# A change to a kernel

A Trainium2 kernel in raw Bass. Each change is traced through the code before it is run; then its result is given, and at the end why.

## The inputs

The reference program's inputs, by name, type and shape:

~~~text
x: float32 [32, 64, 1024]
itok_B_0_15: int32 [32]
itok_B_3_7: int32 [32]
L0_cond_weights: float32 [16, 64, 64]
L0_ffn_weight: float32 [1024, 1024]
L0_ffn_lora_A: float32 [8, 1024, 16]
L0_ffn_lora_B: float32 [8, 16, 1024]
L0_ffn_gw1: float32 [32, 1024]
L0_ffn_gb1: float32 [32]
L0_ffn_ln_gamma: float32 [32]
L0_ffn_ln_beta: float32 [32]
L0_ffn_gw2: float32 [8, 32]
L0_ffn_gb2: float32 [8]
L1_cond_weight: float32 [8, 1024, 1024]
L1_ffn_w_gate: float32 [2752, 1024]
L1_ffn_w_up: float32 [2752, 1024]
L1_ffn_w_down: float32 [1024, 2752]
~~~

## The kernel

This version passes the check below. Parts that the changes do not touch are left out, as marked.

~~~python
from contextlib import ExitStack
import concourse.bass as bass
from concourse import mybir
F32 = mybir.dt.float32
F16 = mybir.dt.float16
I8 = mybir.dt.int8
I32 = mybir.dt.int32
U8 = mybir.dt.uint8
I16 = mybir.dt.int16
ALU = mybir.AluOpType
ACT = mybir.ActivationFunctionType
X = mybir.AxisListType.X
ds = bass.ds
P = 128
NB, SEQ, D = 32, 64, 1024
NTOK = NB * SEQ
NT = NTOK // P
KC = D // P
H = D // 2
E, R, GH = 8, 16, 32
ER = E * R
CAPACITY = 3 * NTOK // E
NADP = 8
NSLOT = (NB + NADP) // 2
INNER = 2752
IC = (INNER + P - 1) // P
LAST = INNER - (IC - 1) * P
GRP = 512
HALF = GRP // 2
NP = IC // 2
NG = NTOK // GRP
TPG = GRP // P
READ_DUMMY, WRITE_DUMMY, SECOND_DUMMY = NB, NB + 2, NB + 3
ACT_COLS = (NB + 4) * SEQ
ACT_SCALE = 2.0 ** 4
WGT_SCALE = 2.0 ** 10
PROD = ACT_SCALE * WGT_SCALE
INTER_SCALE = 2.0 ** 4
ROUND = 1.5 * 2.0 ** 23 + 15360.0
BITS = 15360.0
LN_EPS = 1e-5
Q_EPS = 1e-5
NPIECE_G = 16
PIECE_G = INNER * D // P // NPIECE_G
NPIECE = 12
PIECE = -(-INNER * D // P // NPIECE)
F_PERM, F_COND, F_READ, F_WRITE, F_SECOND, F_RANK, F_ADP, F_CUM, F_USED = 0, 32, 64, 84, 104, 124, 144, 152, 160
NFIELD = 161
GATE_STEPS = ((1, 0, 0, True), (3, 3, 2, True), (4, 4, 1, True), (5, 5, 3, True),
              (2, 1, 0, False), (6, 2, 2, False), (0, 6, 3, False))
STEPS = ((1, 0, 0, True), (3, 3, 2, True), (4, 4, 1, True), (5, 5, 3, True),
         (0, 1, 0, False), (6, 2, 2, False), (2, 6, 3, False))
def build_program(nc, x, adapter_id, cond_id, cond_w, w0, lora_a, lora_b, gw1, gb1, ln_g, ln_b, gw2, gb2,
                  w1, w_gate, w_up, w_down, out):
    ctx = ExitStack()
    with ctx:
        def sb(name, shape, dt):
            return ctx.enter_context(nc.sbuf_tensor(name, shape, dt))
        def sem(name):
            return ctx.enter_context(nc.semaphore(name))
        w1s_dram = nc.dram_tensor("w1s_scratch", [NADP, KC, P, 2 * D], F16, kind="Internal").ap()
        x1_dram = nc.dram_tensor("x1_scratch", [NTOK, D], F32, kind="Internal").ap()
        wa_dram = nc.dram_tensor("wa_scratch", [NP, P, 2, 7 * H], F16, kind="Internal").ap()
        wb_dram = nc.dram_tensor("wb_scratch", [7, P, NP, H], F16, kind="Internal").ap()
        act_t = sb("act_t", [P, 2, KC, ACT_COLS], F16)
        region_q = sb("region_q", [P, 66 * 1024], U8)
        region_w = sb("region_w", [P, 80 * 1024], U8)
        def view(region, kb, dims, dt):
            n = 1
            for d in dims:
                n *= d
            at = int(kb * 1024)
            size = {F32: 4, I32: 4, F16: 2}[dt]
            v = region[:, at:at + n * size].bitcast(dt)
            names = "abcd"[:len(dims)]
            if len(dims) == 1:
                return v
            return v.rearrange(f"p ({' '.join(names)}) -> p {' '.join(names)}", **dict(zip(names, dims)))
        w_nat = [view(region_q, 4 * i, [D], F32) for i in range(4)]
        w_split = [view(region_q, 16 + 4 * i, [2, D], F16) for i in range(4)]
        x_nat = [view(region_q, 32 + 4 * i, [D], F32) for i in range(2)]
        x1_nat = [view(region_q, 40 + 4 * i, [D], F32) for i in range(2)]
        mix_nat = [x_nat[0], x_nat[1], view(region_q, 48, [D], F32), view(region_q, 52, [D], F32)]
        gw1_nat = x1_nat[0]
        tmpw_t = view(region_q, 48, [2, NTOK], F16)
        lora_a_nat = view(region_q, 56, [KC, E, R], F32)
        lora_b_nat = x1_nat[1]
        lb = view(region_q, 60, [2, D], F16)
        gate_prod = view(region_q, 16, [NT // 2, E, GH], F32)
        w0_t = view(region_w, 0, [KC, 2, KC, P], F16)
        cond_bd = view(region_w, 32, [NT, P], F32)
        tmp = view(region_w, 40, [NT, ER + GH], F32)
        ag = view(region_w, 50, [2, KC, ER + GH], F16)
        tmpw = view(region_w, 64, [NT, E, R], F32)
        w1_t = region_w[:, 0:64 * 1024].bitcast(F16).rearrange("p (b s k o) -> p b s k o", b=2, s=2, k=KC)
        z_nat = [view(region_q, 58 + 4 * i, [D], F32) for i in range(2)]
        stat_in = [view(region_w, 64, [2, PIECE], F32), view(region_q, 0, [2, PIECE], F32)]
        stat_gate = [view(region_w, 64 + 8 * i, [PIECE_G], F32) for i in range(2)]
# ... lines 99 to 114 left out
        ident = sb("ident", [P, P], F32)
# ... lines 116 to 152 left out
        pair = [ctx.enter_context(nc.psum_tensor(f"pair{i}", [P, D], F32)) for i in range(4)]
        def q_bank(ic, kind):
            return bank16((6, 7, 6 if isinstance(ic, int) and ic < 2 else 4)[kind])
        ix_ps = pair[0]
        def bank16(i):
            return pair[i // 2][:, (i % 2) * H:(i % 2 + 1) * H].bitcast(F16)
# ... lines 159 to 188 left out
        tmpw_ready = sem("tmpw_ready")
        gate_std = sem("gate_std")
        gate_exp = sem("gate_exp")
        counted = sem("counted")
        tmpw_transposed = sem("tmpw_transposed")
        tmpw_high = sem("tmpw_high")
        tmpw_low = sem("tmpw_low")
        acc_released = sem("acc_released")
        main_done = sem("main_done")
        x1_transposed = sem("x1_transposed")
        x1_high = sem("x1_high")
        x1_low = sem("x1_low")
        x1_stored = [sem(f"x1_stored{i}") for i in range(2)]
        w1_loaded = sem("w1_loaded")
        stat_loaded = [sem(f"stat_loaded{i}") for i in range(2)]
        stat_done = sem("stat_done")
        gate_loaded = [sem(f"gate_loaded{i}") for i in range(2)]
        gate_summed = sem("gate_summed")
        stat_summed = sem("stat_summed")
# ... lines 208 to 215 left out
        z_low = sem("z_low")
# ... lines 217 to 264 left out
        def loop(eng, start, end):
            return nc.Fori(start, end, engines=bass.OrderedEngineSet([eng.engine]), hint_back_edge=True)
        def wait_if(eng, sem, n):
            if not isinstance(n, int) or n > 0:
                eng.wait_ge(sem, n)
        def at(a, i):
            if isinstance(i, int):
                return a[:, i]
            names = "bcd"[:len(a.shape) - 2]
            return a[:, ds(i, 1)].rearrange(f"p x {' '.join(names)} -> p (x {names[0]}) {' '.join(names[1:])}")
        def chunked(a):
            return a.rearrange("p (k c) -> p k c", k=KC)
        def field(eng, at, i, hi, least=0):
            return eng.value_load(ixi[0:1, ds(at + i, 1)], min_val=least, max_val=hi)
        wd_view = w_down.rearrange("(t p) i -> p t i", p=P)
        def load_q(eng, p, h, n, last=False):
            rows, cols = ((IC - 1) * P, LAST) if last else ((p + h * NP) * P, P)
            for kind, src in enumerate((w_gate, w_up)):
                if not isinstance(p, int) or n >= 2:
                    eng.wait_ge(q_turned[kind], n - 1)
                eng.dma_start((wq_gate, wq_up)[kind][h][0:cols, :], src[ds(rows, cols), :])\
                   .then_inc(wq_loaded[2 * kind + h], 16)
            if not isinstance(p, int) or n >= 1:
                eng.wait_ge(q_turned[2], n)
            eng.dma_start(wq_down.rearrange("p (t i) -> p t i", t=KC)[:, :, 0:cols],
                          wd_view[:, :, ds((p + h * NP - 1) * P + P, cols)]).then_inc(wq_loaded[4], 16)
        def store_wa(eng, p, h, n):
            eng.wait_ge(wa_ready, n + 1)
            eng.dma_start(wa_dram[ds(p, 1), :, h].rearrange("a p n -> (a p) n"),
                          wa[h][:, 1:8, :].rearrange("p a b -> p (a b)")).then_inc(wa_stored[h], 16)
        def store_wb(eng, p):
            eng.wait_ge(wb_ready, p + 1)
            eng.dma_start(wb_dram[:, :, ds(p, 1), :].rearrange("o p a d -> p o (a d)"), wd[:, 0:7, :])\
               .then_inc(wb_stored, 16)
        def bank(s, i):
            return pair[2 * s + i // 2][:, (i % 2) * H:(i % 2 + 1) * H]
        NPREP0 = KC
        W0_PAIR = (3, 1, 0, 2)
        INDEX_ALL = 7
        FIRST_OPTIONAL = NSLOT - 3
        def prep_slot(r1):
            return r1 % 2 if r1 < KC else r1 % 4
        def loads(t, q):
            return 16 * (2 + (KC // 2 if q < 2 else 0) + t - 1)
        def stores(t, q):
            return 16 * ((KC // 2 if q < 2 else 0) + t - 2)
        block = ctx.enter_context(nc.Block())
        @block.sync
        def _(sp):
            def load_w(rows, r, slot):
                if isinstance(r, int) and r < NPREP0:
                    wait_if(sp, w_transposed, r - 3)
                else:
                    sp.wait_ge(w_low, r - 3)
                sp.dma_start(w_nat[slot], rows).then_inc(w_loaded[slot], 16)
            def load_pair(dst, done, t):
                b0 = field(sp, F_PERM, 2 * t, NB - 1)
                b1 = field(sp, F_PERM, 2 * t + 1, NB - 1)
                sp.dma_start(dst[0:SEQ, :], x_rows[ds(b0 * SEQ, SEQ), :]).then_inc(done, 16)
                sp.dma_start(dst[SEQ:P, :], x_rows[ds(b1 * SEQ, SEQ), :]).then_inc(done, 16)
            def load_mix(t, slot):
                wait_if(sp, y_done, t - 3)
                load_pair(mix_nat[slot], mix_loaded[slot], t)
            gate_flat = w_gate.rearrange("a b -> (a b)").rearrange("(p n) -> p n", p=P)
            def load_gate(p, s):
                wait_if(sp, gate_summed, p - 1)
                sp.dma_start(stat_gate[s], gate_flat[:, ds(p * PIECE_G, PIECE_G)]).then_inc(gate_loaded[s], 16)
# ... lines 332 to 350 left out
            for dst, src in ((g1b[:, :], gb1), (lng[:, :], ln_g), (lnb[:, :], ln_b),
                             (g2w, gw2.rearrange("e h -> (e h)")), (g2b[:, :], gb2)):
                sp.dma_start(dst, src.partition_broadcast(P)).then_inc(small_loaded, 16)
            sp.wait_ge(index_ready, INDEX_ALL)
            row_0 = field(sp, F_ADP, 0, NADP - 1) * D
# ... lines 356 to 362 left out
                    load_mix(4 * i + c, c)
                    if c % 2 == 1:
                        load_w(w1_rows[ds(row_0 + 2 * i * P + c // 2 * P, P), :], NPREP0 + 2 * i + c // 2 + 2, c // 2)
                    if c < 2:
                        load_gate(2 * i + c, c)
            for t in range(2):
                sp.wait_ge(y_done, NT)
                load_pair(x_nat[t], x_loaded[t], t)
            sp.wait_ge(w_low, NPREP0 + KC)
            def layer0(i, pieces):
                for s in range(2):
                    t = 2 * i + s
                    used = field(sp, F_USED, 0, NADP)
                    row_i = field(sp, F_ADP, i, NADP - 1) * D
                    with sp.If(used > i):
                        for q in range(4):
                            load_w(w1_rows[ds(row_i + (4 * s + q) * P, P), :], NPREP0 + 4 * t + q, q)
                    sp.wait_ge(acc_released, t - 1)
                    load_pair(x_nat[s], x_loaded[s], t)
                    if pieces:
                        load_gate(t, s)
            with sp.Fori(1, NT // 4) as i:
                layer0(i, False)
            with sp.Fori(NT // 4, NT // 2) as i:
                layer0(i, True)
            def load_rank(r):
                for s in range(2):
                    sp.dma_start_transpose(w1_t[:, (r + 1) % 2, s],
                                           w1s_dram[r].rearrange("o p n -> (o p) n")[:, s * D:(s + 1) * D])\
                      .then_inc(w1_loaded, 16)
            sp.wait_ge(tmpw_low, 2)
            for s in range(2):
                sp.wait_ge(w_stored[s], 16 * KC // 2)
            load_rank(0)
            sp.wait_ge(main_done, NT)
            used = field(sp, F_USED, 0, NADP)
            for r in range(1, NADP):
                before = field(sp, F_CUM, r - 2, NSLOT, least=1) if r >= 2 else None
                with sp.If(used > r):
                    for s in range(4):
# ... lines 403 to 420 left out
            def load_products(q, o):
                wait_if(sp, step_done, q - 1)
                sp.dma_start(ring_b[(q + 1) % 2], wb_dram[o]).then_inc(step_loaded[(q + 1) % 2], 16)
            def load_unit(q, u, s):
                sp.wait_ge(step_done, q - 1)
                sp.dma_start(ring[s], wa_dram[ds(u, 1)].rearrange("a p h n -> (a p) (h n)"))\
                  .then_inc(step_loaded[s], 16)
            def load_res(g):
                for tt in range(TPG):
                    if tt == 0:
                        sp.wait_ge(inter_low, NP * (g + 1))
                    wait_if(sp, out_stored[tt], 32 * g)
                    sp.dma_start(res[tt], x1_dram[(TPG * g + tt) * P:(TPG * g + tt + 1) * P, :])\
                      .then_inc(res_loaded[tt], 16)
            def store_out(g, tt, done, n):
                m = TPG * g + tt
                b0 = field(sp, F_PERM, 2 * m, NB - 1)
                b1 = field(sp, F_PERM, 2 * m + 1, NB - 1)
                sp.wait_ge(done, n)
                sp.dma_start(out_rows[ds(b0 * SEQ, SEQ), :], res[tt][0:SEQ, :]).then_inc(out_stored[tt], 16)
                sp.dma_start(out_rows[ds(b1 * SEQ, SEQ), :], res[tt][SEQ:P, :]).then_inc(out_stored[tt], 16)
# ... lines 442 to 477 left out
        def _(pool):
            pool.iota(iota_i[:, :], pattern=[[1, NB]], base=0, channel_multiplier=0).then_inc(consts_ready, 1)
            pool.iota(part_i[:, :], pattern=[[0, 1]], base=0, channel_multiplier=1).then_inc(consts_ready, 1)
            pool.memset(ones[:, :], 1.0).then_inc(consts_ready, 1)
            pool.memset(ident[:, :], 0.0).then_inc(consts_ready, 1)
            pool.memset(ident16[:, :], 0.0).then_inc(consts_ready, 1)
            pool.wait_ge(consts_ready, 5)
# ... lines 485 to 488 left out
            def load_cond(t, slot):
                c0 = field(pool, F_COND, 2 * t, 15)
                c1 = field(pool, F_COND, 2 * t + 1, 15)
                wait_if(pool, cond_loaded[slot], 8 * (t - slot))
                pool.dma_start(at(cond_bd[0:SEQ], t)[:, 0:SEQ], cond_rows[ds(c0 * SEQ, SEQ), :])\
                    .then_inc(cond_loaded[slot], 16)
                pool.dma_start(at(cond_bd[SEQ:P], t)[:, SEQ:P], cond_rows[ds(c1 * SEQ, SEQ), :])\
                    .then_inc(cond_loaded[slot], 16)
# ... lines 497 to 500 left out
            with pool.Fori(1, 4) as i:
                for c in range(4):
                    load_cond(4 * i + c, c)
            pool.memset(act_t[:, :, :, NTOK:ACT_COLS], 0.0).then_inc(consts_ready, 1)
            def turn_b(p):
                pool.wait_ge(q_out[2], 2 * p + 2)
                pool.tensor_tensor(wd[:, 3], wd[:, 7], wd[:, 0], ALU.subtract).then_inc(wb_step, 1)
                pool.tensor_tensor(wd[:, 5], wd[:, 2], wd[:, 7], ALU.subtract).then_inc(wb_step, 1)
                pool.wait_ge(wb_step, 3 * p + 2)
                pool.tensor_tensor(wd[:, 4], wd[:, 5], wd[:, 0], ALU.add).then_inc(wb_step, 1)
                pool.wait_ge(wb_step, 3 * p + 3)
                pool.tensor_tensor(wd[:, 6], wd[:, 1], wd[:, 4], ALU.subtract).then_inc(wb_ready, 1)
            def low_inter(g, u, s):
                pool.wait_ge(inter_high, g * NP + u + 1)
                pool.tensor_tensor(at(iop[:, 1], u), st[s][:, 0:7], at(iop[:, 0], u), ALU.subtract)\
                    .then_inc(inter_low, 1)
# ... lines 517 to 528 left out
        def _(pe):
            def transpose8(dst, src, idn):
                for k in range(KC):
                    mm = pe.transpose(dst[:, k * P:(k + 1) * P], src[:, k * P:(k + 1) * P], idn[:, :])
                return mm
            def prep(r, slot, loads, p, free):
                pe.wait_ge(w_loaded[slot], loads)
                wait_if(pe, w_low, free)
                transpose8(pair[p], w_nat[slot], ident).then_inc(w_transposed, 1)
            def ix_sum(dst, lhs, rhs):
                return pe.matmul(dst, lhs, rhs, start=True, stop=True)
            def prep_w0(r):
                if r == 2:
                    pe.wait_ge(index_ready, INDEX_ALL)
                if r == 3:
                    pe.wait_ge(ag_low, 1)
                prep(r, r % 4, 16 * (r // 4 + 1), W0_PAIR[r % 4], r - 3)
# ... lines 546 to 571 left out
            def mix(t, slot, s, loads):
                pe.wait_ge(mix_loaded[slot], loads)
                pe.wait_ge(cond_loaded[slot], loads)
                wait_if(pe, y_low, t - 1)
                for k in range(KC):
                    mm = pe.matmul(pair[s][:, k * P:(k + 1) * P], mix_nat[slot][:, k * P:(k + 1) * P],
                                   at(cond_bd, t), start=True, stop=True)
                mm.then_inc(y_done, 1)
            def gate(t, s):
                pe.wait_ge(y_low, t + 1)
                wait_if(pe, tmp_copied, t - 1)
                dst = pair[2][:, s * H:s * H + ER + GH]
                n = 0
                for k in range(KC):
                    for a, b in ((0, 0), (0, 1), (1, 0)):
                        mm = pe.matmul(dst, act_t[:, a, k, ds(t * P, P)], ag[:, b, k, :],
                                       start=(n == 0), stop=(n == 3 * KC - 1))
                        n += 1
                mm.then_inc(tmp_done, 1)
# ... lines 591 to 601 left out
            def main(t, s, q):
                if q == 0:
                    wait_if(pe, acc_released, t - 1)
                for k in (2 * q, 2 * q + 1):
                    for a, b in ((0, 0), (0, 1), (1, 0)):
                        for h in range(2):
                            pe.matmul(pair[s][:, h * H:(h + 1) * H], act_t[:, a, k, ds(t * P, P)],
                                      w0_t[:, 4 * h:4 * h + 4, b, k, :],
                                      start=(k == 0 and a + b == 0), stop=False)
            def lora(t, s):
                for a, b in ((0, 0), (0, 1), (1, 0)):
                    for h in range(2):
                        mm = pe.matmul(pair[s][:, h * H:(h + 1) * H], tmpw_t[:, a, ds(t * P, P)],
                                       lb[:, b, h * H:(h + 1) * H], start=False, stop=(a == 1))
                mm.then_inc(main_done, 1)
            def turn_x1(t, s):
                pe.wait_ge(acc_released, t + 1)
                wait_if(pe, x1_low, t)
                transpose8(pair[2], x1_nat[s], ident).then_inc(x1_transposed, 1)
            pe.wait_ge(y_low, NT)
            for t in range(2):
                for q in range(4):
                    main(t, t, q)
            pe.wait_ge(count_ready, 1)
            pe.matmul(pair[3][:, 0:2 * E], ones[:, :], cnt[:, :, :].rearrange("p a b -> p (a b)"),
                      start=True, stop=True).then_inc(counted, 1)
            pe.wait_ge(tmpw_ready, 1)
            pe.wait_ge(tmp_copied, NT)
            for t in range(NT):
                mm = pe.transpose(pair[2 + t // 8][:, (t % 8) * P:(t % 8 + 1) * P],
                                  tmpw[:, t, :, :].rearrange("p a b -> p (a b)"), ident[:, :])
                if t % 8 == 7:
                    mm.then_inc(tmpw_transposed, 1)
            pe.wait_ge(tmpw_low, 2)
            lora(0, 0)
            lora(1, 1)
            turn_x1(0, 0)
            def layer0(i):
                for s in range(2):
                    t = 2 * i + s
                    main(t, s, 0)
                    turn_x1(t - 1, 1 - s)
                    for q in range(1, 4):
                        main(t, s, q)
                    lora(t, s)
            with loop(pe, 1, NT // 2) as i:
                layer0(i)
            def linear(k, s):
                rank = field(pe, F_RANK, k, NADP - 1)
                at = field(pe, F_READ, k, NB * SEQ)
                if isinstance(k, int) and k == 0:
                    pe.wait_ge(x1_low, 2)
                    pe.wait_ge(acc_released, NT)
                pe.wait_ge(w1_loaded, rank * 32 + 32)
                wait_if(pe, z_copied_a, k - 1)
                wait_if(pe, z_copied_v, k - 1)
                buf = (rank + 1) % 2
                n = 0
                for c in range(KC):
                    for a, b in ((0, 0), (0, 1), (1, 0)):
                        for h in range(2):
                            mm = pe.matmul(pair[s][:, h * H:(h + 1) * H], act_t[:, a, c, ds(at, P)],
                                           w1_t[:, ds(buf, 1), b, c, h * H:(h + 1) * H].rearrange("p x o -> p (x o)"),
                                           start=(n == 0), stop=(n == 3 * KC - 1))
                        n += 1
                mm.then_inc(z_done, 1)
            def linear_t(k, s):
                pe.wait_ge(z_copied_a, k + 1)
                pe.wait_ge(z_copied_v, k + 1)
                pe.wait_ge(x1_low, NT) if isinstance(k, int) and k == 0 else wait_if(pe, z_low, k)
                transpose8(pair[2], z_nat[s], ident).then_inc(z_transposed, 1)
            pe.wait_ge(consts_ready, 9)
            def layer1(i):
                linear(2 * i + 1, 1)
                linear_t(2 * i, 0)
                linear(2 * i + 2, 0)
                linear_t(2 * i + 1, 1)
            linear(0, 0)
            turn_x1(NT - 1, 1)
            linear(1, 1)
            linear_t(0, 0)
            pe.wait_ge(x1_low, NT)
            linear(2, 0)
            linear_t(1, 1)
            with loop(pe, 1, NSLOT // 2 - 4) as i:
                layer1(i)
            def halves(a):
                return a.bitcast(F16).rearrange("p (k c two) -> p k c two", k=KC, two=2)[:, :, :, 0]
            def turn_q(n, h, kinds=(0, 1, 2)):
                for kind in kinds:
                    pe.wait_ge(rounded[kind], n + 1)
                    if isinstance(n, int) and n < 2 and kind == 2:
                        pe.wait_ge(q_out[0], n + 1)
                    elif isinstance(n, int) and 0 < n <= 2 and kind == 0:
# ... lines 696 to 703 left out
            def linear_opt(k, s):
                pairs = field(pe, F_CUM, NADP - 1, NSLOT)
                with pe.If(pairs > k):
                    linear(k, s)
                with pe.If(pairs <= k):
                    pe.wait_ge(z_copied_a, k - 1)
                    pe.wait_ge(z_copied_v, k - 1)
                    pe.transpose(pair[s][:, 0:P], ident[:, :], ident[:, :]).then_inc(z_done, 1)
            def linear_t_opt(k, s):
                pairs = field(pe, F_CUM, NADP - 1, NSLOT)
                with pe.If(pairs > k):
                    linear_t(k, s)
                with pe.If(pairs <= k):
                    pe.wait_ge(z_copied_a, k + 1)
                    pe.wait_ge(z_copied_v, k + 1)
                    pe.wait_ge(z_low, k)
                    pe.transpose(pair[2][:, 0:P], ident[:, :], ident[:, :]).then_inc(z_transposed, 1)
            k = FIRST_OPTIONAL
            linear(k - 4, 1)
# ... lines 723 to 742 left out
            def gate_up(n, s):
                pe.wait_ge(q_out[0], n + 1)
                pe.wait_ge(q_out[1], n + 1)
                wait_if(pe, prod_done, n - 1)
                for dst, first in ((pair[0], 2), (pair[1], 0)):
                    for k in range(KC):
                        for a in range(2):
                            mm = pe.matmul(dst[:, s * H:(s + 1) * H],
                                           wa[s][:, first + k // 4, (k % 4) * P:(k % 4 + 1) * P],
                                           act_t[:, a, k, 0:GRP],
                                           start=(k == 0 and a == 0), stop=(k == KC - 1 and a == 1))
                mm.then_inc(gu_done, 1)
            def token_op(g, o, k):
                if o < 3:
                    at_g, quarter = g, (0, 2, 3)[o]
                else:
                    at_g, quarter = g - 1, o - 3
                c = at_g * GRP + quarter % 2 * HALF
                return [act_t[:, a, quarter // 2 * 4 + k, c:c + HALF] for a in range(2)]
            def unit(g, i, s):
# ... lines 763 to 770 left out
                for j in range(7):
# ... lines 772 to 778 left out
                    for h in (1, 0):
                        for k in range(KC // 2):
                            moving = token_op(g, o_b, k)
                            for a in range(2):
                                mm = pe.matmul(bank(s_bank, b)[:, (1 - h) * HALF:(2 - h) * HALF],
# ... lines 784 to 787 left out
                                               skip_group_check=True)
                    mm.then_inc(gs_done if j < 6 else step_done, 1)
            def down(g):
                for j in range(7):
# ... lines 792 to 795 left out
                    for part in ((range(0, NP - 1), range(NP - 1, NP)) if j == 0 else (range(NP),)):
                        for tp in range(2):
# ... lines 798 to 822 left out
                            if part[-1] == NP - 1:
                                mm.then_inc(dn_done if tp == 0 else step_done, 1)
            gate_up(0, 0)
            pe.wait_ge(z_low, NSLOT)
            turn_q(2, 0)
            gate_up(1, 1)
# ... lines 829 to 846 left out
        def _(act):
            def high(dst, src, scale):
                return act.activation(dst, src, ACT.Copy, scale=scale)
            ps8 = [p[:, :].rearrange("p (k c) -> p k c", k=KC) for p in pair]
            def high_w0(r):
                act.wait_ge(w_transposed, r + 1)
                high(w0_t[:, r, 0], ps8[W0_PAIR[r % 4]], WGT_SCALE).then_inc(w_high, 1)
            high_w0(0)
            high_w0(1)
# ... lines 856 to 860 left out
            act.wait_ge(lora_loaded, 16 * (KC + 1))
            high(ag[:, 0, :, 0:ER], lora_a_nat.rearrange("p k e r -> p k (e r)"), WGT_SCALE).then_inc(ag_high, 1)
            high(lb[:, 0, :], lora_b_nat, WGT_SCALE).then_inc(ag_high, 1)
            def y_part(t, s):
                act.wait_ge(y_done, t + 1)
                high(act_t[:, 0, :, ds(t * P, P)], ps8[s], ACT_SCALE).then_inc(y_high, 1)
            def tmp_part(t, s):
                act.wait_ge(tmp_done, t + 1)
                high(at(tmp, t),
                     pair[2][:, s * H:s * H + ER + GH], 1.0 / PROD).then_inc(tmp_copied, 1)
            def w_part(r1, slot, before, count):
                act.wait_ge(w_loaded[slot], count)
                wait_if(act, w_stored[slot], before)
                high(w_split[slot][:, 0], w_nat[slot], WGT_SCALE).then_inc(w_high, 1)
            def store_w(r1, slot):
                act.wait_ge(w_low, NPREP0 + r1 + 1)
                act.dma_start(w1s_rows[ds(r1, 1)].rearrange("a p n -> (a p) n"),
                              w_split[slot].rearrange("p s i -> p (s i)")).then_inc(w_stored[slot], 16)
# ... lines 879 to 896 left out
            store_w(KC - 1, 1)
            act.wait_ge(var_ready, 1)
            act.activation(row[:, 2, :], row[:, 1, :], ACT.Sqrt).then_inc(gate_std, 1)
            act.wait_ge(gap_ready, 1)
            act.activation(row[:, 5, :], row[:, 4, :], ACT.Exp).then_inc(gate_exp, 1)
            for i in range(2):
                act.wait_ge(tmpw_transposed, i + 1)
                high(tmpw_t[:, 0, i * D:(i + 1) * D], pair[2 + i][:, :], 1.0).then_inc(tmpw_high, 1)
            def x1_part(t, s):
                act.wait_ge(x1_transposed, t + 1)
                high(act_t[:, 0, :, ds(t * P, P)], ps8[2], ACT_SCALE).then_inc(x1_high, 1)
                act.dma_start(x1_dram[ds(t * P, P), :], x1_nat[s]).then_inc(x1_stored[s], 16)
            def layer0(i):
                for s in range(2):
                    t = 2 * i + s
                    x1_part(t - 1, 1 - s)
                    used = field(act, F_USED, 0, NADP)
                    with act.If(used > i):
                        for q in range(4):
                            w_part(4 * t + q, q, stores(t, q), loads(t, q))
                            if q > 0:
                                store_w(4 * t + q - 1, q - 1)
                        store_w(4 * t + 3, 3)
# ... lines 920 to 925 left out
            def load_piece(p, s, last=False):
                wait_if(act, stat_done, p - 1)
                n = PIECE if not last else INNER * D // P - (NPIECE - 1) * PIECE
                for w in range(2):
                    act.dma_start(stat_in[s][:, w, 0:n], flat[w][:, ds(p * PIECE, n)])\
                       .then_inc(stat_loaded[s], 16)
            def copy_z(k, s):
                act.wait_ge(z_done, k + 1)
                high(z_nat[s][:, 0:H], pair[s][:, 0:H], 1.0 / PROD).then_inc(z_copied_a, 1)
            def high_z(k):
                d0 = field(act, F_WRITE, k, WRITE_DUMMY * SEQ)
                d1 = field(act, F_SECOND, k, SECOND_DUMMY * SEQ)
                act.wait_ge(z_transposed, k + 1)
                high(act_t[:, 0, :, ds(d0, SEQ)], ps8[2][:, :, 0:SEQ], ACT_SCALE)
                high(act_t[:, 0, :, ds(d1, SEQ)], ps8[2][:, :, SEQ:P], ACT_SCALE).then_inc(z_high, 1)
            for s in range(2):
                act.wait_ge(w_stored[s], stores(2, s))
            used = field(act, F_USED, 0, NADP)
            for r in range(1, NADP):
                with act.If(used > r):
                    for s in range(4):
                        act.wait_ge(w_stored[s], stores(2 * r + 2, s))
            load_piece(0, 0)
            load_piece(1, 1)
            copy_z(0, 0)
            def layer1(i, more, last=False):
                copy_z(2 * i + 1, 1)
                high_z(2 * i)
                if more:
                    load_piece(2 * i + 2, 0)
                copy_z(2 * i + 2, 0)
                high_z(2 * i + 1)
                if more:
                    load_piece(2 * i + 3, 1, last)
# ... lines 960 to 964 left out
            def round_q(n, h):
                for kind in (1, 2):
                    act.wait_ge(clipped[kind], n + 1)
                    tile = (wq_gate[h], wq_up[h], wq_down)[kind]
                    act.activation(tile, tile, ACT.Copy, bias=ROUND, scale=inv[:, kind:kind + 1])                       .then_inc(rounded[kind], 1)
            def store_q(n, h, p, kinds=(0, 1, 2)):
                for kind in kinds:
# ... lines 972 to 980 left out
                    else:
                        dst = wd[:, 0:8:7] if h == 0 else wd[:, 1:3]
                    act.activation(dst, src, ACT.Copy, bias=-BITS).then_inc(q_out[kind], 1)
            def scale_gate(n, s):
                act.wait_ge(gu_done, n + 1)
                wait_if(act, prod_done, n - 1)
                act.activation(gate_s[s], pair[0][:, s * H:(s + 1) * H], ACT.Copy, scale=inter_c[:, 0:1])                   .then_inc(gate_scaled, 1)
            def high_inter(g, u, s):
                act.wait_ge(st_ready, g * NP + u + 1)
                act.activation(at(iop[:, 0], u), st[s][:, 0:7], ACT.Copy).then_inc(inter_high, 1)
            def copy_p1(g, u, s):
                base = NP * (g - 1) + u
                act.wait_ge(gs_done, 6 * base + 1)
                wait_if(act, u2_done, base)
                act.activation(p1_s, bank((s + g) % 2, 0), ACT.Copy).then_inc(p1_copied, 1)
            def down(g):
                for tp in range(2):
                    if tp == 0:
                        act.wait_ge(dn_done, 7 * g + 1)
                    else:
                        act.wait_ge(step_done, 18 * g + 1)
                    if g == 0 and tp == 0:
                        for h in range(2):
                            act.wait_ge(wa_stored[h], 16 * NP)
                    if g > 0:
                        act.wait_ge(inter1_done, NP * g)
                    act.activation(dp1[tp], bank((NP + g + tp) % 2, 0), ACT.Copy).then_inc(dp1_copied, 1)
            def high_t(g, k):
                act.wait_ge(t_ready, 4 * g + k + 1)
                act.activation(act_t[:, 0, k::4, g * GRP:(g + 1) * GRP],
                               t32[:, :, :].rearrange("p (q a) c -> p q (a c)", q=2), ACT.Copy).then_inc(t_high, 1)
            def copy_z_opt(k, s):
                pairs = field(act, F_CUM, NADP - 1, NSLOT)
                with act.If(pairs > k):
                    copy_z(k, s)
                with act.If(pairs <= k):
                    act.wait_ge(z_done, k + 1)
                    high(z_nat[s][0:1, 0:1], pair[s][0:1, 0:1], 1.0).then_inc(z_copied_a, 1)
            def high_z_opt(k):
                pairs = field(act, F_CUM, NADP - 1, NSLOT)
                with act.If(pairs > k):
                    high_z(k)
                with act.If(pairs <= k):
                    act.wait_ge(z_transposed, k + 1)
                    high(act_t[0:1, 0, 0, WRITE_DUMMY * SEQ:WRITE_DUMMY * SEQ + 1], pair[2][0:1, 0:1], 1.0)\
                        .then_inc(z_high, 1)
# ... lines 1027 to 1090 left out
        def _(v):
            ps8 = [p[:, :].rearrange("p (k c) -> p k c", k=KC) for p in pair]
            def low(dst, src, scale, hi):
                return v.scalar_tensor_tensor(out=dst, in0=src, scalar=scale, in1=hi,
                                              op0=ALU.mult, op1=ALU.subtract)
            step = [0]
            def then(instruction):
                step[0] += 1
                instruction.then_inc(index_step, 1)
                v.wait_ge(index_step, step[0])
            def compare(dst, row, column, op, scale=None):
                if scale is None:
                    return v.tensor_scalar(dst, row, column, None, op)
                return v.tensor_scalar(dst, row, column, scale, op, ALU.mult)
# ... lines 1105 to 1157 left out
            def low_w0(r):
                v.wait_ge(w_high, r + 1)
                low(w0_t[:, r, 1], ps8[W0_PAIR[r % 4]], WGT_SCALE, w0_t[:, r, 0]).then_inc(w_low, 1)
            low_w0(0)
            low_w0(1)
# ... lines 1163 to 1167 left out
            v.wait_ge(ag_high, 3)
            low(lb[:, 1, :], lora_b_nat, WGT_SCALE, lb[:, 0, :]).then_inc(ag_low, 1)
            low(ag[:, 1, :, 0:ER], lora_a_nat.rearrange("p k e r -> p k (e r)"), WGT_SCALE,
                ag[:, 0, :, 0:ER]).then_inc(ag_low, 1)
            def low_y(t, s):
                v.wait_ge(y_high, t + 1)
                low(act_t[:, 1, :, ds(t * P, P)], ps8[s], ACT_SCALE, act_t[:, 0, :, ds(t * P, P)])\
                    .then_inc(y_low, 1)
            def low_w(r1, slot):
                v.wait_ge(w_high, NPREP0 + r1 + 1)
                low(w_split[slot][:, 1], w_nat[slot], WGT_SCALE, w_split[slot][:, 0]).then_inc(w_low, 1)
            def sum_gate(p, s, loads):
                v.wait_ge(gate_loaded[s], loads)
                v.tensor_reduce(stat_g[:, ds(p, 1)], stat_gate[s], X, ALU.add,
                                apply_absolute_value=True).then_inc(gate_summed, 1)
# ... lines 1183 to 1196 left out
            def gthen(instruction):
                count[0] += 1
                instruction.then_inc(gate_step, 1)
                v.wait_ge(gate_step, count[0])
            def per_channel(a, n=NT):
                return a.unsqueeze(1).broadcast_to([P, n, a.shape[1]])
            def per_token(a, n):
                return a.unsqueeze(2).broadcast_to([P, NT, n])
# ... lines 1205 to 1237 left out
            def choose(top, one):
                gthen(v.tensor_reduce(top, gt, X, ALU.max))
                gthen(v.tensor_tensor(is_top, gt, per_token(top, E), ALU.is_equal))
                gthen(v.scalar_tensor_tensor(out=gl, in0=is_top, scalar=-float(E), in1=per_channel(iota[:, 0:E]),
                                             op0=ALU.mult, op1=ALU.add))
                gthen(v.tensor_reduce(total, gl, X, ALU.min))
                gthen(v.tensor_tensor(one, gl, per_token(total, E), ALU.is_equal))
# ... lines 1245 to 1266 left out
            for i in range(2):
                v.wait_ge(tmpw_high, i + 1)
                low(tmpw_t[:, 1, i * D:(i + 1) * D], pair[2 + i][:, :], 1.0, tmpw_t[:, 0, i * D:(i + 1) * D])\
                    .then_inc(tmpw_low, 1)
            def residual(t, s):
                v.wait_ge(main_done, t + 1)
                v.wait_ge(x_loaded[s], 32 * (t // 2 + 1) if isinstance(t, int) else 16 * t + 32 - 16 * s)
                wait_if(v, x1_stored[s], 8 * (t - s))
                v.scalar_tensor_tensor(out=x1_nat[s], in0=pair[s][:, :], scalar=1.0 / PROD, in1=x_nat[s],
                                       op0=ALU.mult, op1=ALU.add).then_inc(acc_released, 1)
            def low_x1(t):
                v.wait_ge(x1_high, t + 1)
                low(act_t[:, 1, :, ds(t * P, P)], ps8[2], ACT_SCALE, act_t[:, 0, :, ds(t * P, P)])\
                    .then_inc(x1_low, 1)
            residual(0, 0)
            residual(1, 1)
            low_x1(0)
            def layer0(i, pieces):
                for s in range(2):
                    t = 2 * i + s
                    low_x1(t - 1)
                    used = field(v, F_USED, 0, NADP)
                    with v.If(used > i):
                        for q in range(4):
                            low_w(4 * t + q, q)
                    if pieces:
                        sum_gate(t, s, 16 * i + 16)
                    residual(t, s)
            with v.Fori(1, NT // 4) as i:
                layer0(i, False)
            with v.Fori(NT // 4, NT // 2) as i:
                layer0(i, True)
            low_x1(NT - 1)
            v.wait_ge(gate_summed, NPIECE_G)
            v.tensor_reduce(ssum[:, 0:1], stat_g[:, :], X, ALU.add).then_inc(stat_summed, 1)
            def copy_z(k, s):
                v.wait_ge(z_done, k + 1)
                v.tensor_scalar(z_nat[s][:, H:D], pair[s][:, H:D], 1.0 / PROD, None, ALU.mult).then_inc(z_copied_v, 1)
            def low_z(k, last=False):
                d0 = field(v, F_WRITE, k, WRITE_DUMMY * SEQ)
                d1 = field(v, F_SECOND, k, SECOND_DUMMY * SEQ)
                v.wait_ge(z_high, k + 1)
                low(act_t[:, 1, :, ds(d0, SEQ)], ps8[2][:, :, 0:SEQ], ACT_SCALE, act_t[:, 0, :, ds(d0, SEQ)])
                low(act_t[:, 1, :, ds(d1, SEQ)], ps8[2][:, :, SEQ:P], ACT_SCALE, act_t[:, 0, :, ds(d1, SEQ)])\
                    .then_inc(z_low, 1)
            def sum_piece(p, s, loads, last=False):
                n = PIECE if not last else INNER * D // P - (NPIECE - 1) * PIECE
                v.wait_ge(stat_loaded[s], loads)
                v.tensor_reduce(stat[:, :, ds(p, 1)].rearrange("p a b -> p (a b)"), stat_in[s][:, :, 0:n], X, ALU.add,
                                apply_absolute_value=True).then_inc(stat_done, 1)
            def layer1(i, last=False):
                copy_z(2 * i + 1, 1)
                low_z(2 * i)
                sum_piece(2 * i, 0, 32 * i + 32)
                copy_z(2 * i + 2, 0)
                low_z(2 * i + 1)
                sum_piece(2 * i + 1, 1, 32 * i + 32, last)
            copy_z(0, 0)
            with v.Fori(0, NPIECE // 2 - 1) as i:
                layer1(i)
            layer1(NPIECE // 2 - 1, last=True)
            v.wait_ge(stat_done, NPIECE)
            v.tensor_reduce(ssum[:, 1:3], stat[:, :, :], X, ALU.add).then_inc(stat_summed, 1)
            def copy_z_opt(k, s):
                pairs = field(v, F_CUM, NADP - 1, NSLOT)
                with v.If(pairs > k):
                    copy_z(k, s)
                with v.If(pairs <= k):
                    v.wait_ge(z_done, k + 1)
                    v.tensor_copy(z_nat[s][0:1, H:H + 1], pair[s][0:1, H:H + 1]).then_inc(z_copied_v, 1)
            def low_z_opt(k):
                pairs = field(v, F_CUM, NADP - 1, NSLOT)
                with v.If(pairs > k):
                    low_z(k)
                with v.If(pairs <= k):
                    v.wait_ge(z_high, k + 1)
                    v.tensor_copy(act_t[0:1, 1, 0, WRITE_DUMMY * SEQ:WRITE_DUMMY * SEQ + 1], pair[2][0:1, 0:1])\
                     .then_inc(z_low, 1)
            def quantize(n, h, p, last=False):
                for kind, slot, count in ((0, h, p), (1, 2 + h, p), (2, 4, n)):
                    tile = (wq_gate[h], wq_up[h], wq_down)[kind]
                    if last:
                        v.wait_ge(q_turned[kind], n - 1 if kind < 2 else n)
                        rest = chunked(tile)[:, :, LAST:P] if kind == 2 else tile[LAST:P, :]
                        v.memset(rest, 0.0).then_inc(zeroed, 1)
                        v.wait_ge(zeroed, kind + 1)
                    v.wait_ge(wq_loaded[slot], 16 * count + 16)
                    v.tensor_scalar(tile, tile, clip[:, kind:kind + 1], nclip[:, kind:kind + 1], ALU.min, ALU.max)                     .then_inc(clipped[kind], 1)
                v.wait_ge(clipped[0], n + 1)
                v.tensor_scalar(wq_gate[h], wq_gate[h], inv[:, 0:1], ROUND, ALU.mult, ALU.add).then_inc(rounded[0], 1)
            def turn_a(n, h):
                t = wa[h]
                v.wait_ge(q_out[0], n + 1)
                v.wait_ge(q_out[1], n + 1)
                v.tensor_tensor(t[:, 4], t[:, 0], t[:, 1], ALU.add).then_inc(wa_step, 1)
                v.tensor_tensor(t[:, 6], t[:, 2], t[:, 0], ALU.subtract).then_inc(wa_step, 1)
                v.wait_ge(wa_step, 3 * n + 2)
                v.tensor_tensor(t[:, 5], t[:, 4], t[:, 2], ALU.subtract).then_inc(wa_step, 1)
                v.wait_ge(wa_step, 3 * n + 3)
                v.tensor_tensor(t[:, 7], t[:, 3], t[:, 5], ALU.subtract).then_inc(wa_ready, 1)
            def inter_sums(s, steps):
                t = st[s]
                v.tensor_tensor(t[:, 3], t[:, 7], t[:, 2], ALU.add).then_inc(st_step, 1)
                v.tensor_tensor(t[:, 5], t[:, 1], t[:, 7], ALU.subtract).then_inc(st_step, 1)
                v.wait_ge(st_step, steps + 2)
                v.tensor_tensor(t[:, 4], t[:, 3], t[:, 1], ALU.subtract).then_inc(st_step, 1)
                v.wait_ge(st_step, steps + 3)
                v.tensor_tensor(t[:, 6], t[:, 0], t[:, 4], ALU.subtract).then_inc(st_ready, 1)
            def product(n, h, p, s):
                v.wait_ge(gate_scaled, n + 1)
                if h == 0:
                    wait_if(v, inter_low, p - 1)
                dst = st[s][:, 1:8:6] if h == 0 else st[s][:, 0:3:2]
                v.tensor_tensor(dst, pair[1][:, h * H:(h + 1) * H].rearrange("p (a b) -> p a b", a=2),
                                gate_s[h].rearrange("p (a b) -> p a b", a=2), ALU.mult).then_inc(prod_done, 1)
                if h == 1:
                    v.wait_ge(prod_done, n + 1)
                    inter_sums(s, 3 * p)
# ... lines 1385 to 1418 left out
            def turn_t(g, k):
                n = 4 * g + k
                wait_if(v, t_high, n)
                cols = slice((g + 1) * GRP, (g + 2) * GRP)
                v.tensor_tensor(z32, act_t[:, 0, k::4, cols], act_t[:, 1, k::4, cols], ALU.add).then_inc(t_step, 1)
                v.wait_ge(t_step, 4 * n + 1)
                z11, z12, z21, z22 = [z32[:, q, r * HALF:(r + 1) * HALF] for q in range(2) for r in range(2)]
# ... lines 1426 to 1433 left out
                v.tensor_tensor(act_t[:, 1, k::4, own], t32[:, :, :].rearrange("p (q a) c -> p q (a c)", q=2),
                                act_t[:, 0, k::4, own], ALU.subtract).then_inc(t_low, 1)
            def down(g):
                def wait_product(j, tp):
                    if tp == 0:
                        v.wait_ge(dn_done, 7 * g + j + 1)
                    else:
                        v.wait_ge(step_done, 18 * g + j + 1)
                def onto(dst, src):
                    return v.scalar_tensor_tensor(out=dst, in0=src, scalar=out_c[:, 0:1], in1=dst,
                                                  op0=ALU.mult, op1=ALU.add)
# ... lines 1445 to 1537 left out
_INS = ['x', 'itok_B_3_7', 'itok_B_0_15', 'L0_cond_weights', 'L0_ffn_weight', 'L0_ffn_lora_A', 'L0_ffn_lora_B',
        'L0_ffn_gw1', 'L0_ffn_gb1', 'L0_ffn_ln_gamma', 'L0_ffn_ln_beta', 'L0_ffn_gw2', 'L0_ffn_gb2',
        'L1_cond_weight', 'L1_ffn_w_gate', 'L1_ffn_w_up', 'L1_ffn_w_down']
def kernel(**inputs):
# ... lines 1542 to 1547 left out
    for name in _INS:
        a = _np.ascontiguousarray(inputs[name])
        arrays[f"in_{name}"] = a
        args.append(nc.dram_tensor(f"in_{name}", a.shape, _mybir.dt.from_np(a.dtype), kind="ExternalInput").ap())
    args.append(nc.dram_tensor("out", (NB, SEQ, D), F32, kind="ExternalOutput").ap())
# ... lines 1553 to 1556 left out
~~~

## The check

Each version is built for the chip and then run in the instruction-level simulator with its race detector on. The run must end, and the outputs must be finite and agree with the reference within bounds. A version can fail by a data race, a semaphore race, a deadlock, NaN or inf, wrong values, a read of memory that it has not written, or a refusal by the build. The simulator fills memory that was never written with NaN and refuses most reads of bytes that still belong to an earlier tile.

## Change 1, to the kernel above

~~~diff
--- before.py
+++ after.py
@@ -81,6 +81,8 @@
         x_nat = [view(region_q, 32 + 4 * i, [D], F32) for i in range(2)]
         x1_nat = [view(region_q, 40 + 4 * i, [D], F32) for i in range(2)]
         mix_nat = [x_nat[0], x_nat[1], view(region_q, 48, [D], F32), view(region_q, 52, [D], F32)]
+        x1_high16 = [view(region_q, 56, [D], F16), view(region_q, 64, [D], F16)]
+        x1_low16 = [view(region_q, 58, [D], F16), view(region_w, 69.5, [D], F16)]
         gw1_nat = x1_nat[0]
         tmpw_t = view(region_q, 48, [2, NTOK], F16)
         lora_a_nat = view(region_q, 56, [KC, E, R], F32)
@@ -195,7 +197,7 @@
         tmpw_low = sem("tmpw_low")
         acc_released = sem("acc_released")
         main_done = sem("main_done")
-        x1_transposed = sem("x1_transposed")
+        x1_turned = sem("x1_turned")
         x1_high = sem("x1_high")
         x1_low = sem("x1_low")
         x1_stored = [sem(f"x1_stored{i}") for i in range(2)]
@@ -369,6 +371,10 @@
                 sp.wait_ge(y_done, NT)
                 load_pair(x_nat[t], x_loaded[t], t)
             sp.wait_ge(w_low, NPREP0 + KC)
+            def turn_x1(t, s):
+                sp.wait_ge(x1_low, t + 1)
+                for a, src in ((0, x1_high16[s]), (1, x1_low16[s])):
+                    sp.dma_start_transpose(act_t[:, a, :, ds(t * P, P)], src).then_inc(x1_turned, 16)
             def layer0(i, pieces):
                 for s in range(2):
                     t = 2 * i + s
@@ -379,12 +385,15 @@
                             load_w(w1_rows[ds(row_i + (4 * s + q) * P, P), :], NPREP0 + 4 * t + q, q)
                     sp.wait_ge(acc_released, t - 1)
                     load_pair(x_nat[s], x_loaded[s], t)
+                    turn_x1(t - 2, s)
                     if pieces:
                         load_gate(t, s)
             with sp.Fori(1, NT // 4) as i:
                 layer0(i, False)
             with sp.Fori(NT // 4, NT // 2) as i:
                 layer0(i, True)
+            for s in range(2):
+                turn_x1(NT - 2 + s, s)
             def load_rank(r):
                 for s in range(2):
                     sp.dma_start_transpose(w1_t[:, (r + 1) % 2, s],
@@ -614,10 +623,6 @@
                         mm = pe.matmul(pair[s][:, h * H:(h + 1) * H], tmpw_t[:, a, ds(t * P, P)],
                                        lb[:, b, h * H:(h + 1) * H], start=False, stop=(a == 1))
                 mm.then_inc(main_done, 1)
-            def turn_x1(t, s):
-                pe.wait_ge(acc_released, t + 1)
-                wait_if(pe, x1_low, t)
-                transpose8(pair[2], x1_nat[s], ident).then_inc(x1_transposed, 1)
             pe.wait_ge(y_low, NT)
             for t in range(2):
                 for q in range(4):
@@ -635,12 +640,10 @@
             pe.wait_ge(tmpw_low, 2)
             lora(0, 0)
             lora(1, 1)
-            turn_x1(0, 0)
             def layer0(i):
                 for s in range(2):
                     t = 2 * i + s
                     main(t, s, 0)
-                    turn_x1(t - 1, 1 - s)
                     for q in range(1, 4):
                         main(t, s, q)
                     lora(t, s)
@@ -650,7 +653,7 @@
                 rank = field(pe, F_RANK, k, NADP - 1)
                 at = field(pe, F_READ, k, NB * SEQ)
                 if isinstance(k, int) and k == 0:
-                    pe.wait_ge(x1_low, 2)
+                    pe.wait_ge(x1_turned, 64)
                     pe.wait_ge(acc_released, NT)
                 pe.wait_ge(w1_loaded, rank * 32 + 32)
                 wait_if(pe, z_copied_a, k - 1)
@@ -668,7 +671,7 @@
             def linear_t(k, s):
                 pe.wait_ge(z_copied_a, k + 1)
                 pe.wait_ge(z_copied_v, k + 1)
-                pe.wait_ge(x1_low, NT) if isinstance(k, int) and k == 0 else wait_if(pe, z_low, k)
+                pe.wait_ge(x1_turned, 32 * NT) if isinstance(k, int) and k == 0 else wait_if(pe, z_low, k)
                 transpose8(pair[2], z_nat[s], ident).then_inc(z_transposed, 1)
             pe.wait_ge(consts_ready, 9)
             def layer1(i):
@@ -677,10 +680,9 @@
                 linear(2 * i + 2, 0)
                 linear_t(2 * i + 1, 1)
             linear(0, 0)
-            turn_x1(NT - 1, 1)
             linear(1, 1)
             linear_t(0, 0)
-            pe.wait_ge(x1_low, NT)
+            pe.wait_ge(x1_turned, 32 * NT)
             linear(2, 0)
             linear_t(1, 1)
             with loop(pe, 1, NSLOT // 2 - 4) as i:
@@ -903,8 +905,10 @@
                 act.wait_ge(tmpw_transposed, i + 1)
                 high(tmpw_t[:, 0, i * D:(i + 1) * D], pair[2 + i][:, :], 1.0).then_inc(tmpw_high, 1)
             def x1_part(t, s):
-                act.wait_ge(x1_transposed, t + 1)
-                high(act_t[:, 0, :, ds(t * P, P)], ps8[2], ACT_SCALE).then_inc(x1_high, 1)
+                act.wait_ge(acc_released, t + 1)
+                if not isinstance(t, int) or t >= 2:
+                    act.wait_ge(x1_turned, 32 * (t - 1))
+                high(x1_high16[s], x1_nat[s], ACT_SCALE).then_inc(x1_high, 1)
                 act.dma_start(x1_dram[ds(t * P, P), :], x1_nat[s]).then_inc(x1_stored[s], 16)
             def layer0(i):
                 for s in range(2):
@@ -945,6 +949,7 @@
                 with act.If(used > r):
                     for s in range(4):
                         act.wait_ge(w_stored[s], stores(2 * r + 2, s))
+            act.wait_ge(x1_turned, 32 * NT)
             load_piece(0, 0)
             load_piece(1, 1)
             copy_z(0, 0)
@@ -1274,17 +1279,16 @@
                 wait_if(v, x1_stored[s], 8 * (t - s))
                 v.scalar_tensor_tensor(out=x1_nat[s], in0=pair[s][:, :], scalar=1.0 / PROD, in1=x_nat[s],
                                        op0=ALU.mult, op1=ALU.add).then_inc(acc_released, 1)
-            def low_x1(t):
+            def low_x1(t, s):
                 v.wait_ge(x1_high, t + 1)
-                low(act_t[:, 1, :, ds(t * P, P)], ps8[2], ACT_SCALE, act_t[:, 0, :, ds(t * P, P)])\
-                    .then_inc(x1_low, 1)
+                low(x1_low16[s], x1_nat[s], ACT_SCALE, x1_high16[s]).then_inc(x1_low, 1)
             residual(0, 0)
             residual(1, 1)
-            low_x1(0)
+            low_x1(0, 0)
             def layer0(i, pieces):
                 for s in range(2):
                     t = 2 * i + s
-                    low_x1(t - 1)
+                    low_x1(t - 1, 1 - s)
                     used = field(v, F_USED, 0, NADP)
                     with v.If(used > i):
                         for q in range(4):
@@ -1296,7 +1300,7 @@
                 layer0(i, False)
             with v.Fori(NT // 4, NT // 2) as i:
                 layer0(i, True)
-            low_x1(NT - 1)
+            low_x1(NT - 1, 1)
             v.wait_ge(gate_summed, NPIECE_G)
             v.tensor_reduce(ssum[:, 0:1], stat_g[:, :], X, ALU.add).then_inc(stat_summed, 1)
             def copy_z(k, s):
@@ -1321,6 +1325,7 @@
                 copy_z(2 * i + 2, 0)
                 low_z(2 * i + 1)
                 sum_piece(2 * i + 1, 1, 32 * i + 32, last)
+            v.wait_ge(x1_turned, 32 * NT)
             copy_z(0, 0)
             with v.Fori(0, NPIECE // 2 - 1) as i:
                 layer1(i)
~~~

### Trace

1. The hunks, in order.
 - Views: `x1_high16` at region_q 56 and 64 KiB, `x1_low16` at region_q 58 and region_w 69.5 KiB, 2 KiB each.
 - Semaphore `x1_transposed` becomes `x1_turned`.
 - sync: new `turn_x1(t, s)` with two `dma_start_transpose` into `act_t[:, a, :, ds(t * P, P)]`, each +16; called as `turn_x1(t - 2, s)` in `layer0`, then for t = 14, 15.
 - tensor: `turn_x1` removed along with its `acc_released` and `x1_low` waits; `x1_low` waits become `x1_turned` 64 and 512.
 - scalar: `x1_part` writes `x1_high16[s]`, waiting on `acc_released` and `32 * (t - 1)`; a 512 wait precedes `load_piece(0, 0)`.
 - vector: `low_x1(t, s)` writes `x1_low16[s]`; a 512 wait precedes `copy_z(0, 0)`.

2. Do the new views overlap something live? `lora_a_nat` is 56 to 60 KiB. It is read into `ag`, and `prep_w0(3)` waits on `ag_low` before the PE reaches any `main`, so those reads precede `acc_released`. `lb` (60 to 64) is not touched. `tmpw` (region_w 64 to 72) covers `x1_low16[1]`, but `lora` follows `tmpw_low` 2, hence follows the transposes of `tmpw`. `stat_gate[0]` takes 1376 * 4 = 5504 bytes, ending at 69.375 KiB, and `stat_gate[1]` starts at 72; 69.5 to 71.5 fits between.

3. Later users: `stat_in[0]` starts at region_w 64 and runs 2 * 1835 * 4 = 14680 bytes, across `x1_low16[1]`. Its load follows `act.wait_ge(x1_turned, 32 * NT)`. `z_nat[0]` (58 to 62) and `z_nat[1]` (62 to 66) are written by scalar and vector, both behind the 512 wait. 512 is the grand total, 16 turns of 32, so it can only mean everything landed. Lines 99 to 114 are left out and may hold more views.

4. Is the transpose legal and of the right shape? The source is [128, 1024] F16 and the destination [128, 8, 128], so element (p, k, c) comes from (c, 128k + p), as `transpose8` gave. The Trainium skill asks for an SBUF destination, 2-byte dtype, a partition count in sixteens and 32-byte alignment. 71168 / 32 = 2224, an `act_t` row is 2304 * 2 = 4608 = 144 * 32, and the column offset is 256t. All hold. It is issued on sync, which is HWDGE, and `load_rank` also transposes on sync, so there is one transposing stream. Whether the builder takes a register offset here is not settled by the printed lines.

5. Does the removed PE block drop a needed wait? The PE no longer writes `pair[2]` in this phase. Its earlier contents are `tmpw` transposes, released by `tmpw_low` 2. `linear_t(0)` is the next writer, so nothing else reads the bank between. The overwrite of `act_t` columns t follows `x1_low` t+1, from `x1_high`, from `acc_released` t+1, from `main_done` t+1; the reads by `main(t)` are complete.

6. Does `x1_nat[s]` survive until read? `residual(t)` waits on the store of t-2, and vector's `x1_high` wait covers the scalar read. The store and the scalar read are closed.

7. Deadlock? sync at step t issues `load_pair` for t and then waits `x1_low >= t - 1`, which vector produces at its step t-1, before `residual(t-1)`. That needs scalar's `x1_part(t-2)`, which waits for turn t-4, issued at sync step t-2. At step 2: turn 0 needs `low_x1(0, 0)`, made before the loop. At the end: `x1_part(15)` needs 32 * 14 = 448, turns 0 to 13, issued by step 15. The waits form no cycle.

8. Scalar `x1_part(t)` overwrites `x1_high16[s]` under `act.wait_ge(x1_turned, 32 * (t - 1))`. The intent is that turns 0 to t-2 have landed. Can turn t-1 add to the count first? Take t = 2, wait >= 32. Turn 0 (32 counts) is issued at sync step 2. Turn 1 is issued at sync step 3 under `x1_low >= 2`.

9. What orders turn 1's issue after turn 0's completion? `x1_low` 2 comes from `low_x1(1, 1)`, after scalar's `x1_part(1)`, which has no wait on `x1_turned`. At sync step 3, `load_w` needs `w_low` up to NPREP0 + 12, i.e. `low_w(11)` at vector step 2, fed by scalar's `w_part(11)`; on scalar that comes before `x1_part(2)`. `acc_released >= 2` needs `residual(1)`. `load_pair` carries no completion wait. No printed sync line waits on `x1_turned`. So turns 0 and 1 may both be in flight while scalar waits for 32.

10. A middle trip, t = 9: scalar waits for 256, meaning turns 0 to 7. Turn 8 needs only `x1_low` 9, from `x1_part(8)`, which waited for 224 (turns 0 to 6). Turns 7 and 8 overlap again, with four DMAs on one semaphore.

11. Does issue on one queue close this? No. The Trainium skill's DMA page states that completion is not FIFO per issuing engine, and that two DMAs in flight on one semaphore let a wait pass before the earlier has fully landed. Here 32 can be made of part of turn 0 plus part of turn 1. Scalar may then overwrite `x1_high16[0]`, and vector `x1_low16[0]`, while turn 0 still reads them.

12. Neighbouring semaphores are kept apart: `x_loaded`, `w_loaded` and `x1_stored` go by slot, and `load_cond` waits on its own `cond_loaded[slot]` before reusing it. `x1_turned` is one semaphore for two slots. The PE's wait for 64 has the same defect, since later turns also count towards it. `w1_loaded` is a shared count too, but its intervening lines 403 to 420 are left out, so whether the checker lets same-queue transposes count as ordered cannot be read from it.

13. Weighing: spaces, shapes, bank use and progress close. The open fault is `32 * (t - 1)` on a semaphore that two unordered turns increment. It exists on every schedule as a missing order, whereas the resulting overwrite needs bad timing. The forecast is therefore a semaphore race, first met at scalar's wait for 32 in `x1_part(2)`; the remaining chances are a pass if the queue is treated as ordered, or a build refusal of the new transpose.

Verdict before the run: it fails with a semaphore race (chance of passing: 27 in 100).

### Result

The version failed with a semaphore race.

~~~text
SemaphoreRace: Activation (I-12470) waits for semaphore $152 x1_turned >= 32, which can be met by SP (I-693) (incremented it to 16), SP (I-700) (incremented it to 32) and also by SP (I-700) (incremented it to 32), SP (I-823) (incremented it to 48): on hardware the wait may pass after either.
~~~

## Trying a fix

Steps 8 to 12 found it: Activation's `x1_turned >= 32` in `x1_part(2)` should count turn 0, SP I-693 and I-700, yet I-823, turn 1, also counts. Each slot needs its own semaphore at every wait, the PE's 64 included, with `16 * (t - s)` before reuse.

~~~diff
--- before.py
+++ after.py
@@ -198,5 +198,5 @@
         acc_released = sem("acc_released")
         main_done = sem("main_done")
-        x1_turned = sem("x1_turned")
+        x1_turned = [sem(f"x1_turned{i}") for i in range(2)]
         x1_high = sem("x1_high")
         x1_low = sem("x1_low")
@@ -375,5 +375,5 @@
                 sp.wait_ge(x1_low, t + 1)
                 for a, src in ((0, x1_high16[s]), (1, x1_low16[s])):
-                    sp.dma_start_transpose(act_t[:, a, :, ds(t * P, P)], src).then_inc(x1_turned, 16)
+                    sp.dma_start_transpose(act_t[:, a, :, ds(t * P, P)], src).then_inc(x1_turned[s], 16)
             def layer0(i, pieces):
                 for s in range(2):
@@ -654,5 +654,6 @@
                 at = field(pe, F_READ, k, NB * SEQ)
                 if isinstance(k, int) and k == 0:
-                    pe.wait_ge(x1_turned, 64)
+                    for turned in x1_turned:
+                        pe.wait_ge(turned, 32)
                     pe.wait_ge(acc_released, NT)
                 pe.wait_ge(w1_loaded, rank * 32 + 32)
@@ -672,5 +673,9 @@
                 pe.wait_ge(z_copied_a, k + 1)
                 pe.wait_ge(z_copied_v, k + 1)
-                pe.wait_ge(x1_turned, 32 * NT) if isinstance(k, int) and k == 0 else wait_if(pe, z_low, k)
+                if isinstance(k, int) and k == 0:
+                    for turned in x1_turned:
+                        pe.wait_ge(turned, 16 * NT)
+                else:
+                    wait_if(pe, z_low, k)
                 transpose8(pair[2], z_nat[s], ident).then_inc(z_transposed, 1)
             pe.wait_ge(consts_ready, 9)
@@ -683,5 +688,6 @@
             linear(1, 1)
             linear_t(0, 0)
-            pe.wait_ge(x1_turned, 32 * NT)
+            for turned in x1_turned:
+                pe.wait_ge(turned, 16 * NT)
             linear(2, 0)
             linear_t(1, 1)
@@ -907,6 +913,5 @@
             def x1_part(t, s):
                 act.wait_ge(acc_released, t + 1)
-                if not isinstance(t, int) or t >= 2:
-                    act.wait_ge(x1_turned, 32 * (t - 1))
+                wait_if(act, x1_turned[s], 16 * (t - s))
                 high(x1_high16[s], x1_nat[s], ACT_SCALE).then_inc(x1_high, 1)
                 act.dma_start(x1_dram[ds(t * P, P), :], x1_nat[s]).then_inc(x1_stored[s], 16)
@@ -950,5 +955,6 @@
                     for s in range(4):
                         act.wait_ge(w_stored[s], stores(2 * r + 2, s))
-            act.wait_ge(x1_turned, 32 * NT)
+            for turned in x1_turned:
+                act.wait_ge(turned, 16 * NT)
             load_piece(0, 0)
             load_piece(1, 1)
@@ -1326,5 +1332,6 @@
                 low_z(2 * i + 1)
                 sum_piece(2 * i + 1, 1, 32 * i + 32, last)
-            v.wait_ge(x1_turned, 32 * NT)
+            for turned in x1_turned:
+                v.wait_ge(turned, 16 * NT)
             copy_z(0, 0)
             with v.Fori(0, NPIECE // 2 - 1) as i:
~~~

Turn t reaches its slot's semaphore only through `x1_low`, `x1_high` and Activation's wait for turn t - 2, so the slot's increments are ordered. Thus the PE's 32 per slot is sound although turns 2 and 3 may follow. Eight turns per slot give 16 * NT = 256. The patch adds one semaphore and no cycle. The left-out views could still hide an overlap, and the checks on later reads of `act_t` have yet to run; a pass is likelier. Chance of passing: 77 in 100.

The patched version passed the check.

The run confirms one semaphore per slot with `16 * (t - s)`; the patched version was not run on a chip. It cures the fault and keeps the slots' overlap. "at every wait" in the cause goes too far: the waits for `32 * NT` stood for all 16 turns and were split only because the semaphore was. The PE's split of 64 was not tested alone.

## Why change 1 failed

The deciding rule is the message's: a wait is no proof while an unordered increment can stand in for one that it counts. The Trainium skill's DMA page agrees. A chip would be exposed too, since scalar and vector could overwrite a source being read; that was not run. Before the change the PE turned x1, `high` wrote straight into tile t's own columns of `act_t`, and no DMA count stood for a turn.

The trace in hindsight. Steps 8 to 11 decided it, and they hold. Step 2 gives too weak a reason: `prep_w0(3)` waits only for `ag_low` 1, which vector's write of `ag[:, 1, :, ER:ER + GH]` already meets. Vector's read of `lora_a_nat` precedes `acc_released` because vector issues `residual` after it. The result settles step 12's doubt: for the checker, being issued on one queue does not by itself order the increments that two transposes make to one semaphore. It also settles step 4's, since the build accepted the transposes at a register offset. Step 12's second fault, the PE's wait for 64, was not reported separately; the patched version waits for 32 on each of two semaphores instead. Steps 3 and 12 said openly that they touch left-out lines.

To carry over. When engine work becomes DMAs that count on one semaphore for two alternating buffers, check whether the next buffer's DMA is ordered after the previous one has landed, or after the wait that counts the previous one; if it is ordered after neither, a running total does not tell which buffer is free.
